# Attention with projections, gated residuals, normalisation, token routing and expert layers

A Trainium2 kernel in raw Bass, and a series of changes to it. Each change is traced through the code, then its result is given.

Each stage is a `Phase` that owns its SBUF and PSUM tensors and its semaphores, and clears those semaphores behind a barrier when it ends. In `attention` a `Plan` cuts the units into jobs of 256 queries and steps of two key blocks, and each engine walks the same step numbers with a fixed lag. The tensor engine computes score blocks for the row maxima, scores and weighted values in PSUM, the scalar engine exponentiates into a ring of three `probs` slots, and the Pool engine sums some blocks for the denominator. The vector engine reduces maxima and takes reciprocals, Pool multiplies, and the sync engine moves the data by DMA. Within a phase, order between engines comes only from counted semaphore waits, with rings such as `both`, `inv` and `y` reused `DEEP` jobs later.

## The inputs

The reference program's inputs, by name, type and shape:

~~~text
x: float32 [2, 1024, 512]
ctx_512: float32 [2, 2048, 256]
g_xattn: float32 [2]
g_ffn: float32 [2]
L0_xattn_Wk: float32 [512, 512]
L0_xattn_bk: float32 [512]
L0_xattn_Wq: float32 [512, 512]
L0_xattn_bq: float32 [512]
L0_xattn_Wv: float32 [512, 512]
L0_xattn_bv: float32 [512]
L0_xattn_Wck: float32 [256, 512]
L0_xattn_bck: float32 [512]
L0_xattn_Wcq: float32 [512, 512]
L0_xattn_bcq: float32 [512]
L0_xattn_Wcv: float32 [256, 512]
L0_xattn_bcv: float32 [512]
L0_xattn_Wp: float32 [512, 512]
L0_xattn_bp: float32 [512]
L0_ffn_Ws: float32 [512, 8]
L0_ffn_bs: float32 [8]
L0_ffn_W1: float32 [8, 512, 2048]
L0_ffn_b1: float32 [8, 2048]
L0_ffn_W2: float32 [8, 2048, 512]
L0_ffn_b2: float32 [8, 512]
L1_xattn_Wq: float32 [512, 512]
L1_xattn_bq: float32 [512]
L1_xattn_Wk: float32 [256, 512]
L1_xattn_bk: float32 [512]
L1_xattn_Wv: float32 [256, 512]
L1_xattn_bv: float32 [512]
L1_xattn_Wo: float32 [512, 512]
L1_xattn_bo: float32 [512]
L1_ffn_Wr: float32 [512, 8]
L1_ffn_W1: float32 [8, 512, 2048]
L1_ffn_b1: float32 [8, 2048]
L1_ffn_W2: float32 [8, 2048, 512]
L1_ffn_b2: float32 [8, 512]
~~~

## The kernel

This version passes the check below. Parts that the changes do not touch are left out, as marked.

~~~python
from contextlib import ExitStack
import concourse.bass as bass
import numpy as np
from concourse import mybir
F32 = mybir.dt.float32
F32R = mybir.dt.float32r
BF16 = mybir.dt.bfloat16
FP16 = mybir.dt.float16
I32 = mybir.dt.int32
ALU = mybir.AluOpType
ACT = mybir.ActivationFunctionType
AX = mybir.AxisListType
P = 128
B, T, D = 2, 1024, 512
TC, CC = 2048, 256
HEADS, HD = 16, 32
GH = P // HD
NG = HEADS // GH
UNITS = B * NG
BLK = 512
N = B * T
NTILE = N // P
E, F = 8, 2048
FT = F // P
SCALE = float(np.float32(1.0 / np.sqrt(HD)))
EPS = 1e-5
LOW = -1e30
DMA = 16
class Phase:
    def __init__(self, nc, name):
        self.nc, self.name, self.stack, self.sems = nc, name, ExitStack(), []
    def __enter__(self):
        self.stack.__enter__()
        return self
    def __exit__(self, *what):
        if self.sems and what[0] is None and self.name != "keep":
            numbers = sorted(s.num for s in self.sems)
            runs = [n for n in numbers if n - 1 not in numbers]
            for first, after in zip(runs, runs[1:] + [numbers[-1] + 1]):
                self.nc.all_engine_barrier(
                    sems_to_clear=range(first, max(n for n in numbers if n < after) + 1))
        return self.stack.__exit__(*what)
    def sb(self, name, shape, dtype=F32):
        return self.stack.enter_context(self.nc.sbuf_tensor(f"{self.name}_{name}", shape, dtype))
    def ps(self, name, shape=(P, BLK), dtype=F32):
        return self.stack.enter_context(self.nc.psum_tensor(f"{self.name}_{name}", list(shape), dtype))
    def sem(self, name):
        self.sems.append(self.stack.enter_context(self.nc.semaphore(f"{self.name}_{name}")))
        return self.sems[-1]
def constants(nc, keep, g_xattn, g_ffn):
# ... lines 51 to 56 left out
    with Phase(nc, "const") as ph:
# ... lines 58 to 61 left out
        with nc.Block() as block:
            @block.sync
            def _(sp):
                sp.dma_start(c["gates"][:, 0:2], g_xattn.partition_broadcast(P)).then_inc(loaded, DMA)
                sp.dma_start(c["gates"][:, 2:4], g_ffn.partition_broadcast(P)).then_inc(loaded, DMA)
# ... lines 67 to 82 left out
            def _(dve):
                dve.wait_ge(made, 1)
                dve.tensor_copy(c["identr"][:, :], c["ident"][:, :])
                dve.tensor_copy(c["maskq"][:, :], tri[:, 0, :])
                dve.tensor_copy(c["maskk"][:, :], tri[:, 1, :])
                dve.tensor_copy(c["lowerb"][:, :], tri[:, 2, :])
                dve.tensor_copy(c["onesb"][:, :], c["onesf"][:, :])
                dve.tensor_copy(c["slot"][:, :], sloti[:, :]).then_inc(done, 1)
                dve.wait_ge(done, 1)
            @block.scalar
            def _(act):
                act.wait_ge(loaded, 2 * DMA)
                act.activation(c["tanhg"][:, :], c["gates"][:, :], ACT.Tanh).then_inc(ends, 1)
                act.wait_ge(ends, 1)
    return c
def project(nc, name, c, src, tokens, width, norm, rows_out, cols_out):
    C, NT, J = width // P, BLK // P, tokens // BLK
    units = 4 * (len(rows_out) + len(cols_out))
    n_rows = 4 * len(rows_out)
    RING = 4
    PAIRS = B * J // 2
    NORM_AT = 2 if units > 4 else 0
    TURN_AT = max(units // 2, 3)
    with Phase(nc, name) as ph:
# ... lines 107 to 133 left out
        def loop(eng, body):
            with eng.Fori(0, PAIRS - 1) as i:
                for par in range(2):
                    body(i * 2 + par, par, False)
            for par in range(2):
                body(2 * PAIRS - 2 + par, par, par == 1)
        with nc.Block() as block:
            @block.sync
            def _(sp):
# ... lines 143 to 172 left out
                for s in range(RING):
                    sp.wait_ge(stored[s], DMA * whole[s] * B * J + 1)
            @block.gpsimd
            def _(pool):
                pool.dma_start(xin[:, :, :], src[0:BLK, :].rearrange("(t p) d -> p t d", p=P)).then_inc(x_in, DMA)
                with pool.Fori(1, B * J) as i:
                    pool.wait_ge(x_used, i)
                    pool.sem_inc(x_asked, 1)
                    pool.dma_start(xin[:, :, :], src[bass.ds(i * BLK, BLK), :].rearrange("(t p) d -> p t d", p=P)
                                   ).then_inc(x_in, DMA)
            @block.tensor
            def _(pe):
                def turn_tokens(i):
                    pe.wait_ge(normed, i + 1)
                    for ch in range(C):
                        pe.wait_ge(xT_ready, i * C + (ch + 1))
                        for t in range(NT):
                            mm = pe.transpose(turn[ch % 2][:, t * P:(t + 1) * P], xn[:, t, ch * P:(ch + 1) * P],
                                              c["ident"][:, :])
                        mm.then_inc(turned, 1)
# ... lines 193 to 218 left out
            def _(act):
                def deviation(i):
                    if norm:
                        act.wait_ge(var_ready, i + 1)
                        act.activation(std[:, :], mv[:, :, 1], ACT.Sqrt, bias=c["eps"][:, :]).then_inc(std_ready, 1)
                def turned_high(i, par, first=False):
                    for ch in range(C):
                        act.wait_ge(turned, i * C + (ch + 1))
                        if not first and ch == 0:
                            act.wait_ge(product, (i - 1) * units + 1)
                        act.activation(xH[par][:, ch, :], turn[ch % 2][:, :], ACT.Copy).then_inc(x_high, 1)
                def body(i, par, last):
                    for k in range(units):
                        if k == NORM_AT and not last:
                            deviation(i + 1)
                        if k == TURN_AT and not last:
                            turned_high(i + 1, 1 - par)
                        if k >= n_rows:
                            continue
                        act.wait_ge(product, i * units + (k + 2))
                        act.wait_ge(stored[k % RING], i * (DMA * whole[k % RING]) + (DMA * before[k] + 1))
                        act.activation(high[:, k % RING, :], bank[k % RING][:, :], ACT.Identity,
                                       bias=br[:, k // 4, k % 4:k % 4 + 1]).then_inc(split_high, 1)
# ... lines 242 to 250 left out
            def _(dve):
# ... lines 252 to 254 left out
                def prepare(i, first=False):
                    dve.wait_ge(x_in, i * DMA + DMA)
                    if norm:
# ... lines 258 to 265 left out
                        dve.wait_ge(std_ready, i + 1)
                        dve.reciprocal(rstd[:, :], std[:, :]).then_inc(chain, 1)
                        dve.wait_ge(chain, i * links + 2)
                        if not first:
                            dve.wait_ge(turned, i * C)
                        for t in range(NT):
                            op = dve.tensor_scalar(xn[:, t, :], xin[:, t, :], mv[:, t, 0:1], rstd[:, t:t + 1],
                                                   ALU.subtract, ALU.mult)
                        op.then_inc(normed, 1)
                        dve.wait_ge(normed, i + 1)
                        dve.sem_inc(x_used, 1)
                    else:
                        dve.sem_inc(normed, 1)
                def turned_low(i, par):
                    for ch in range(C):
                        dve.wait_ge(x_high, i * C + (ch + 1))
                        dve.tensor_tensor(xL[par][:, ch, :], turn[ch % 2][:, :], xH[par][:, ch, :].bitcast(F32),
                                          ALU.subtract).then_inc(xT_ready, 1)
                    if not norm:
                        dve.sem_inc(x_used, 1)
                def body(i, par, last):
                    rows = 0
                    for k in range(units):
# ... lines 289 to 293 left out
                        if k < n_rows:
                            rows += 1
                            dve.wait_ge(split_high, i * n_rows + rows)
                            dve.scalar_tensor_tensor(out=lowp[:, s, :], in0=bank[s][:, :],
                                                     scalar=br[:, k // 4, k % 4:k % 4 + 1],
                                                     in1=high[:, s, :].bitcast(F32), op0=ALU.add,
                                                     op1=ALU.subtract).then_inc(evacuated, 1)
                        else:
                            dve.wait_ge(product, i * units + (k + 2))
                            dve.wait_ge(stored[s], i * (DMA * whole[s]) + (DMA * before[k] + 1))
                            dve.tensor_tensor(vout[:, s, :], bank[s][:, :], bc[:, (k - n_rows) // 4, :],
                                              ALU.add).then_inc(evacuated, 1)
# ... lines 306 to 314 left out
QB = 256
STEP = 2
LEAD = 4
BUFS, TOPS, ROWS_DEEP = 2, 4, 10
class Unit:
    def __init__(self, keys, causal, q_src, k_src, v_src, y_dst, row):
        self.keys, self.causal, self.row = keys, causal, row
        self.q_src, self.k_src, self.v_src, self.y_dst = q_src, k_src, v_src, y_dst
class Job:
    def __init__(self, unit, u, qb, first):
        self.unit, self.u, self.qb, self.first = unit, u, qb, first
        if unit.causal:
            d = 2 * qb
            self.blocks = [(kb, 0, False) for kb in range(d)] + [(d, 0, True), (d + 1, P, True)]
        else:
            self.blocks = [(kb, 0, False) for kb in range(unit.keys // P)]
        self.steps = len(self.blocks) // STEP
        self.last = first + self.steps - 1
        self.groups = []
        for t in range(QB // P):
            n = (qb * (QB // P) + t + 1) * P if unit.causal else unit.keys
            self.parts = -(-n // BLK)
            for part in range(self.parts):
                cols = min(BLK, n - part * BLK)
                self.groups.append((t, part, cols, unit.causal and part == self.parts - 1))
        whole = [kb for kb, n0, masked in self.blocks if not masked]
        inner = [kb for kb in whole if kb < len(self.blocks) - 3]
        self.pooled = [kb for kb in inner if kb < 2 or kb % 2 == 0] if len(inner) > 2 else []
    def adds(self, step=None):
        below = [kb for kb in self.pooled if step is None or kb < step * STEP]
        return max(0, len(below) - 1)
class Plan:
    def __init__(self, units):
        self.units, self.jobs, n = units, [], 0
        for u, unit in enumerate(units):
            for qb in range(T // QB):
                self.jobs.append(Job(unit, u, qb, n))
                n += self.jobs[-1].steps
        self.steps = n
        self.job_of = [j for j, job in enumerate(self.jobs) for _ in range(job.steps)]
        self.first_of = [min(j.first for j in self.jobs if j.u == u) for u in range(len(units))]
        self.last_of = [max(j.last for j in self.jobs if j.u == u) for u in range(len(units))]
        self.groups = [(j, g) for j, job in enumerate(self.jobs) for g in range(len(job.groups))]
        self.groups_before = [sum(len(x.groups) for x in self.jobs[:j]) for j in range(len(self.jobs) + 1)]
# ... lines 359 to 381 left out
        assert done == len(due)
        self.item, self.turn_item, k = {}, [0] * len(self.jobs), 0
        for j in self.turn_at[-1]:
            self.turn_item[j], k = k, k + 1
        for m in range(n):
            for i in range(3):
                self.item[m, i], k = k, k + 1
            for j in self.turn_at[m]:
                self.turn_item[j], k = k, k + 1
            self.item[m, 3], k = k, k + 1
        self.items = k
        self.unit_groups = [max(self.groups_before[j + 1] for j, x in enumerate(self.jobs) if x.u == u)
                            for u in range(len(units))]
    def free(self, k, m):
        j = self.groups[k][0]
        job = self.jobs[j]
        if job.u >= BUFS and (len(self.unit_max_at) <= job.u - BUFS or m < self.unit_max_at[job.u - BUFS] + 5):
            return False
        if j >= ROWS_DEEP and m <= self.jobs[j - ROWS_DEEP].last:
            return False
        return j < TOPS or m > self.turns[j - TOPS]
    def place(self, k, m):
        self.groups_at[m].append(k)
        j = self.groups[k][0]
        if k + 1 < self.groups_before[j + 1]:
# ... lines 407 to 412 left out
        self.turns.append(turn)
        self.max_at.append(m)
        if j + 1 == len(self.jobs) or self.jobs[j + 1].u > self.jobs[j].u:
            self.unit_max_at.append(m)
    def adds(self, m):
        done = sum(x.adds() for x in self.jobs if x.last < m)
        return done + sum(x.adds(m - x.first) for x in self.jobs if x.first < m <= x.last)
    def ends(self, m):
        j = self.job_of[m]
        return j if self.jobs[j].last == m else None
def attention(nc, name, c, units):
    plan = Plan(units)
    jobs, N_STEPS, N_JOBS = plan.jobs, plan.steps, len(plan.jobs)
    KEYS = max(u.keys for u in units)
    RING, SC, DEEP = 3, 3, 6
    ROWS = GH * QB // P
    with Phase(nc, name) as ph:
        KS = [ph.sb(f"keys{b}", [P, GH, KEYS], F32R) for b in range(BUFS)]
        QS = [ph.sb(f"queries{b}", [P, GH, T], F32R) for b in range(BUFS)]
        VS = [ph.sb(f"values{b}", [P, KEYS // P, P]) for b in range(BUFS)]
        KN = [ph.sb(f"keysn{b}", [P, KEYS], F32R) for b in range(BUFS)]
        QN = [ph.sb(f"queriesn{b}", [P, T], F32R) for b in range(BUFS)]
        probs = ph.sb("probs", [P, RING, STEP, GH, QB])
        psums = ph.sb("psums", [P, 2, GH, QB])
        parts = [ph.sb(f"parts{d}", [P, GH, QB // P, KEYS // BLK]) for d in range(ROWS_DEEP)]
        top = ph.sb("top", [P, TOPS, ROWS])
        topT = ph.sb("topT", [ROWS, TOPS, P], F32R)
        both = [ph.sb(f"both{d}", [P, 2, QB]) for d in range(DEEP)]
        inv = [ph.sb(f"inv{d}", [P, QB]) for d in range(DEEP)]
        y = [ph.sb(f"y{d}", [P, QB]) for d in range(DEEP)]
        sc = ph.ps("sc", (P, SC, BLK))
        mx = ph.ps("mx", (P, GH, BLK))
        acc = ph.ps("acc", (P, 2, QB))
        (scored, exped, valued, max_ready, max_read, top_ready, job_done, drained, normed, added,
         ones_set) = (ph.sem(x) for x in ("scored", "exped", "valued", "max_ready", "max_read", "top_ready",
                                          "job_done", "drained", "normed", "added", "ones_set"))
        flat_in = [ph.sem(f"flat_in{b}") for b in range(BUFS)]
        stack_in = [ph.sem(f"stack_in{b}") for b in range(BUFS)]
        row_set = [ph.sem(f"row_set{d}") for d in range(ROWS_DEEP)]
        inverted = [ph.sem(f"inverted{d}") for d in range(DEEP)]
        y_out = [ph.sem(f"y_out{d}") for d in range(DEEP)]
        FLAT, STACK, ROW, PIECES = 2, 10, QB // P, 4
        def load_flat(sp, u, piece):
            unit, b = units[u], u % BUFS
            if piece == 0:
                sp.dma_start(KN[b][:, 0:unit.keys].bitcast(F32), unit.k_src[unit.row, :, 0, :]).then_inc(flat_in[b], DMA)
            else:
                sp.dma_start(QN[b][:, :].bitcast(F32), unit.q_src[unit.row, :, 0, :]).then_inc(flat_in[b], DMA)
        def load_stack(sp, u, piece):
            unit, b = units[u], u % BUFS
            row, t = piece % 3, unit.keys // P // 4
            if piece < 3:
                half = (0, 1, 0)[row]
                sp.dma_start(KS[b][row * HD:(row + 1) * HD, :, 0:unit.keys].bitcast(F32),
                             unit.k_src[unit.row, :, half, :].rearrange("(h d) n -> d h n", d=HD)
                             ).then_inc(stack_in[b], DMA)
            elif piece < 6:
                half = (0, 0, 1)[row]
                sp.dma_start(QS[b][row * HD:(row + 1) * HD, :, :].bitcast(F32),
                             unit.q_src[unit.row, :, half, :].rearrange("(h d) n -> d h n", d=HD)
                             ).then_inc(stack_in[b], DMA)
            else:
                k0 = (piece - 6) * t
                sp.dma_start(VS[b][:, k0:k0 + t, :],
                             unit.v_src[unit.row, k0 * P:(k0 + t) * P, :].rearrange("(t p) f -> p t f", p=P)
                             ).then_inc(stack_in[b], DMA)
        with nc.Block() as block:
            @block.sync
            def _(sp):
                def set_row(j):
                    job = jobs[j]
                    sp.wait_ge(exped, plan.turn_item[j] + 1)
                    if job.u >= BUFS:
                        sp.wait_ge(valued, plan.last_of[job.u - BUFS] + 1)
                    q0 = job.qb * QB
                    for t in range(QB // P):
                        sp.dma_start(QS[job.u % BUFS][3 * HD:3 * HD + 1, :, q0 + t * P:q0 + (t + 1) * P].bitcast(F32),
                                     topT[t * GH:(t + 1) * GH, j % TOPS, :].bitcast(F32)
                                     ).then_inc(row_set[j % ROWS_DEEP], DMA)
                def store(j):
                    d, job = j % DEEP, jobs[j]
                    sp.wait_ge(normed, j + 1)
                    sp.dma_start(job.unit.y_dst[job.unit.row, :, job.qb * QB:(job.qb + 1) * QB], y[d][:, :]
                                 ).then_inc(y_out[d], DMA)
                for piece in range(FLAT):
                    load_flat(sp, 0, piece)
                for piece in range(STACK):
                    load_stack(sp, 0, piece)
                for piece in range(FLAT):
                    load_flat(sp, 1, piece)
                for j in plan.turn_at[-1]:
                    set_row(j)
                for piece in range(STACK):
                    load_stack(sp, 1, piece)
                for m in range(N_STEPS + 8):
                    if 0 <= m - 7 < N_STEPS and plan.ends(m - 7) is not None:
                        store(plan.ends(m - 7))
                    for j in plan.turn_at.get(m, ()):
                        set_row(j)
                    for u in range(len(units) - BUFS):
                        piece = m - max(plan.unit_max_at[u], 0) - 1
                        if 0 <= piece < FLAT:
                            sp.wait_ge(max_ready, plan.unit_groups[u])
                            load_flat(sp, u + BUFS, piece)
                        for piece in range(2 * (m - plan.last_of[u] - 1), 2 * (m - plan.last_of[u])):
                            if 0 <= piece < STACK:
                                sp.wait_ge(valued, plan.last_of[u] + 1)
                                load_stack(sp, u + BUFS, piece)
                for d in range(DEEP):
                    sp.wait_ge(y_out[d], DMA * len(range(d, N_JOBS, DEEP)))
            @block.gpsimd
            def _(pool):
                for b in range(BUFS):
                    pool.memset(KS[b][3 * HD:3 * HD + 1, :, :].bitcast(F32), 1.0).then_inc(ones_set, 1)
                pool.wait_ge(ones_set, BUFS)
                def normalize(j):
                    d = j % DEEP
                    pool.wait_ge(inverted[d], PIECES * (j // DEEP + 1))
                    if j >= DEEP:
                        pool.wait_ge(y_out[d], DMA * (j // DEEP))
                    pool.tensor_tensor(y[d][:, :], both[d][:, 0, :], inv[d][:, :], ALU.mult).then_inc(normed, 1)
                for m in range(N_STEPS + 8):
                    if 0 <= m - 6 < N_STEPS and plan.ends(m - 6) is not None:
                        normalize(plan.ends(m - 6))
                    if m >= N_STEPS:
                        continue
                    j = plan.job_of[m]
                    job, s = jobs[j], m - jobs[j].first
                    here = [kb for kb in job.pooled if kb // STEP == s]
                    k = plan.adds(m)
                    ps = psums[:, j % 2, :, :]
                    for kb in here:
                        at = probs[:, m % RING, kb % STEP, :, :]
                        if kb == job.pooled[0]:
                            continue
                        pool.wait_ge(exped, plan.item[m, 2 * (kb % STEP) + 1] + 1)
                        if kb == job.pooled[1]:
                            if j >= 2:
                                pool.wait_ge(job_done, j - 1)
                            pool.tensor_tensor(ps, probs[:, m % RING, 0, :, :], at, ALU.add).then_inc(added, 1)
                        else:
                            pool.wait_ge(added, k)
                            pool.tensor_tensor(ps, ps, at, ALU.add).then_inc(added, 1)
                        k += 1
            @block.tensor
            def _(pe):
                def maxima(k):
                    j, g = plan.groups[k]
                    job, (t, part, cols, masked) = jobs[j], jobs[j].groups[g]
                    b = job.u % BUFS
                    if job.qb == 0 and g == 0:
                        pe.wait_ge(flat_in[b], FLAT * DMA * (job.u // BUFS + 1))
                    if k:
                        pe.wait_ge(max_read, k)
                    q0 = (job.qb * (QB // P) + t) * P
                    for h in range(GH):
                        rows_h = slice(h * HD, (h + 1) * HD)
                        mm = pe.matmul(mx[:, h, 0:cols], QN[b][rows_h, q0:q0 + P],
                                       KN[b][rows_h, part * BLK:part * BLK + cols], start=True, stop=True)
                    if masked:
                        for h in range(GH):
                            mm = pe.matmul(mx[:, h, cols - P:cols], c["identr"][:, :], c["maskq"][:, :],
                                           start=False, stop=True, skip_group_check=True)
                    mm.then_inc(max_ready, 1)
                def turn(j):
                    item = plan.turn_item[j]
                    pe.wait_ge(top_ready, j + 1)
                    if item >= SC:
                        pe.wait_ge(exped, item - SC + 1)
                    pe.transpose(sc[0:ROWS, item % SC, 0:P], top[:, j % TOPS, :], c["ident"][:, :]).then_inc(scored, 1)
                def scores(m, i):
                    j, item = plan.job_of[m], plan.item[m, i]
                    job = jobs[j]
                    b = job.u % BUFS
                    if m == job.first and i == 0:
                        if job.qb == 0:
                            pe.wait_ge(ones_set, min(job.u + 1, BUFS))
                            pe.wait_ge(stack_in[b], STACK * DMA * (job.u // BUFS + 1))
                        pe.wait_ge(row_set[j % ROWS_DEEP], ROW * DMA * (j // ROWS_DEEP + 1))
                    if item >= SC:
                        pe.wait_ge(exped, item - SC + 1)
                    kb, n0, masked = job.blocks[(m - job.first) * STEP + i // 2]
                    for half in range(2):
# ... lines 596 to 599 left out
                        if masked:
                            mm = pe.matmul(out[:, n0:n0 + P], c["identr"][:, :], c["maskk"][:, :],
                                           start=False, stop=True, skip_group_check=True)
                    mm.then_inc(scored, 1)
                def values(m):
                    j = plan.job_of[m]
                    job = jobs[j]
                    b = job.u % BUFS
                    pe.wait_ge(exped, plan.item[m, 3] + 1)
                    if m == job.first and j:
                        pe.wait_ge(drained, j)
                    here = job.blocks[(m - job.first) * STEP:(m - job.first + 1) * STEP]
                    for i, (kb, n0, _) in enumerate(here):
# ... lines 613 to 616 left out
                    for i, (kb, n0, _) in enumerate(here):
                        if kb in job.pooled:
                            continue
                        for h in range(GH):
                            mm = pe.matmul(acc[h * HD:(h + 1) * HD, 1, n0:], c["onesf"][:, 0:HD],
                                           probs[:, m % RING, i, h, n0:], start=False, stop=False,
                                           skip_group_check=True)
                    mm.then_inc(valued, 1)
                    if m == job.last:
                        if job.pooled:
                            pe.wait_ge(added, plan.adds(m + 1))
                            for h in range(GH):
                                mm = pe.matmul(acc[h * HD:(h + 1) * HD, 1, :], c["onesf"][:, 0:HD],
                                               psums[:, j % 2, h, :], start=False, stop=True, skip_group_check=True)
                            mm.then_inc(job_done, 1)
                        else:
                            pe.wait_ge(valued, m + 1)
                            pe.sem_inc(job_done, 1)
                for k in plan.groups_at[-1]:
                    maxima(k)
                for j in plan.turn_at[-1]:
                    turn(j)
                for m in range(N_STEPS + 1):
                    if m < N_STEPS:
                        scores(m, 0)
                        scores(m, 1)
                        for k in plan.groups_at[m]:
                            maxima(k)
                        scores(m, 2)
                    if m:
                        values(m - 1)
                    if m < N_STEPS:
                        for j in plan.turn_at[m]:
                            turn(j)
                        scores(m, 3)
            @block.scalar
            def _(act):
                def turned(j):
                    item = plan.turn_item[j]
                    act.wait_ge(scored, item + 1)
                    if j >= TOPS:
                        act.wait_ge(row_set[(j - TOPS) % ROWS_DEEP], ROW * DMA * ((j - TOPS) // ROWS_DEEP + 1))
                    act.activation(topT[:, j % TOPS, :], sc[0:ROWS, item % SC, 0:P], ACT.Copy, scale=-1.0
                                   ).then_inc(exped, 1)
                def exponent(m, i):
                    job, item = jobs[plan.job_of[m]], plan.item[m, i]
                    _, n0, _ = job.blocks[(m - job.first) * STEP + i // 2]
                    if m >= RING and i == 0:
                        act.wait_ge(valued, m - RING + 1)
                        if plan.adds(m - RING + 1):
                            act.wait_ge(added, plan.adds(m - RING + 1))
                    act.wait_ge(scored, item + 1)
                    heads = slice(2 * (i % 2), 2 * (i % 2) + 2)
                    act.activation(probs[:, m % RING, i // 2, heads, n0:],
                                   sc[:, item % SC, :].rearrange("p (h q) -> p h q", q=QB)[:, :, n0:],
                                   ACT.Exp, scale=SCALE).then_inc(exped, 1)
                def drain(j):
                    d = j % DEEP
                    act.wait_ge(job_done, j + 1)
                    if j >= DEEP:
                        act.wait_ge(normed, j - DEEP + 1)
                    act.activation(both[d][:, :, :], acc[:, :, :], ACT.Copy).then_inc(drained, 1)
                for j in plan.turn_at[-1]:
                    turned(j)
                for m in range(N_STEPS + 1):
                    if m < N_STEPS:
                        for i in range(3):
                            exponent(m, i)
                    if m and plan.ends(m - 1) is not None:
                        drain(plan.ends(m - 1))
                    if m < N_STEPS:
                        for j in plan.turn_at[m]:
                            turned(j)
                        exponent(m, 3)
            @block.vector
            def _(dve):
                def reduce(k):
                    j, g = plan.groups[k]
                    t, part, cols, _ = jobs[j].groups[g]
                    dve.wait_ge(max_ready, k + 1)
                    dve.tensor_reduce(parts[j % ROWS_DEEP][:, :, t, part], mx[:, :, 0:cols], AX.X, ALU.max
                                      ).then_inc(max_read, 1)
                    if g == len(jobs[j].groups) - 1:
                        dve.wait_ge(max_read, k + 1)
                        if j >= TOPS:
                            dve.wait_ge(exped, plan.turn_item[j - TOPS] + 1)
                        dve.tensor_reduce(top[:, j % TOPS, :].rearrange("p (t h) -> p h t", h=GH),
                                          parts[j % ROWS_DEEP][:, :, :, 0:jobs[j].parts], AX.X, ALU.max
                                          ).then_inc(top_ready, 1)
                def invert(j, piece):
                    d = j % DEEP
                    if piece == 0:
                        dve.wait_ge(drained, j + 1)
                        if j >= DEEP:
                            dve.wait_ge(normed, j - DEEP + 1)
                    q0 = piece * QB // PIECES
                    dve.reciprocal(inv[d][:, q0:q0 + QB // PIECES], both[d][:, 1, q0:q0 + QB // PIECES]
                                   ).then_inc(inverted[d], 1)
                for k in plan.groups_at[-1]:
                    reduce(k)
                for m in range(N_STEPS + 6):
                    if m < N_STEPS:
                        for k in plan.groups_at[m]:
                            reduce(k)
                    for piece in range(PIECES):
                        if 0 <= m - 2 - piece < N_STEPS and plan.ends(m - 2 - piece) is not None:
                            invert(plan.ends(m - 2 - piece), piece)
def out_stage(nc, name, c, yT, w_out, b_out, gate, res, dst, xn_dst, w_router, b_router, logits):
    C, NT, J = D // P, BLK // P, T // BLK
    with Phase(nc, name) as ph:
        wo = ph.sb("wo", [P, C, D])
        bo = ph.sb("bo", [P, D])
        wr = ph.sb("wr", [P, C, E])
        br = ph.sb("br", [P, E])
        yin = [ph.sb(f"yin{n}", [P, C, BLK]) for n in range(len(yT))]
        yt = ph.sb("yt", [P, C, BLK]) if len(yT) > 1 else yin[0]
        y_ready = ph.sem("y_ready")
        xres = ph.sb("xres", [P, NT, D])
        xnew = ph.sb("xnew", [P, NT, D])
# ... lines 736 to 752 left out
        BLOCKS = B * J
        with nc.Block() as block:
            @block.sync
            def _(sp):
# ... lines 757 to 759 left out
                if b_router is not None:
                    sp.dma_start(br[:, :], b_router.partition_broadcast(P)).then_inc(weights, DMA)
                def rows(tensor, i):
                    return tensor[i * BLK:(i + 1) * BLK, :].rearrange("(t p) d -> p t d", p=P)
                for i in range(BLOCKS + 1):
                    if i < BLOCKS:
# ... lines 766 to 774 left out
                        if i > 0:
                            sp.wait_ge(sum_ready, i)
                        sp.dma_start(xres[:, :, :], rows(res, i)).then_inc(res_in, DMA)
                    if i > 0:
                        sp.wait_ge(sum_ready, i)
                        sp.dma_start(rows(dst, i - 1), xnew[:, :, :]).then_inc(x_stored, DMA)
                        sp.wait_ge(xn_ready, i)
                        sp.dma_start(rows(xn_dst, i - 1), xn[:, :, :]).then_inc(xn_stored, DMA)
                sp.wait_ge(x_stored, DMA * BLOCKS)
                sp.wait_ge(xn_stored, DMA * BLOCKS)
# ... lines 785 to 820 left out
            def _(act):
                with act.Fori(0, BLOCKS) as i:
                    act.wait_ge(var_ready, i + 1)
                    act.activation(std[:, :], mv[:, :, 1], ACT.Sqrt, bias=c["eps"][:, :]).then_inc(std_ready, 1)
            @block.vector
            def _(dve):
# ... lines 827 to 832 left out
                def add_heads(i, first=False):
                    if len(yT) > 1:
                        dve.wait_ge(y_in, i * (len(yT) * DMA) + len(yT) * DMA)
                        if not first:
                            dve.wait_ge(product, i * NT)
                        dve.tensor_tensor(yt[:, :, :], yin[0][:, :, :], yin[1][:, :, :], ALU.add
                                          ).then_inc(y_ready, 1)
                def add_bias(i):
                    for t in range(NT):
                        dve.wait_ge(product, i * NT + t + 1)
                        op = dve.tensor_tensor(tmp[:, t, :], bank[t][:, :], bo[:, :], ALU.add)
                    op.then_inc(banks_read, 1)
                def residual_and_norm(i, first=False):
# ... lines 846 to 849 left out
                    dve.scalar_tensor_tensor(out=xnew[:, :, :], in0=tmp[:, :, :], scalar=gate, in1=xres[:, :, :],
                                             op0=ALU.mult, op1=ALU.add).then_inc(sum_ready, 1)
                    dve.wait_ge(sum_ready, i + 1)
                    for t in range(NT):
# ... lines 854 to 860 left out
                    dve.wait_ge(std_ready, i + 1)
                    dve.reciprocal(rstd[:, :], std[:, :]).then_inc(rstd_ready, 1)
                    dve.wait_ge(rstd_ready, i + 1)
                    if not first:
# ... lines 865 to 869 left out
                def copy_turned(i):
                    for ch in range(C):
                        dve.wait_ge(turned, i * C - C + ch + 1)
                        dve.tensor_copy(xT[:, ch, :], turn[ch % 2][:, :]).then_inc(xT_ready, 1)
                    dve.wait_ge(routed, i)
                    dve.tensor_tensor(logits[:, bass.ds(i * NT - NT, NT), :], lg[:, :, :],
                                      br[:, :].unsqueeze(1).to_broadcast([P, NT, E]), ALU.add).then_inc(copied, 1)
                add_heads(0, True)
                add_bias(0)
# ... lines 879 to 890 left out
def route(nc, name, c, logits, k, gate, index, weight):
    ST = k // P
    NV = 5
    ROUNDS = 15
# ... lines 895 to 921 left out
        def over_tokens(tile):
            return tile.unsqueeze(1).to_broadcast([P, NTILE, E])
        def over_experts(tile):
            return tile.unsqueeze(2).to_broadcast([P, NTILE, E])
        with nc.Block() as block:
            @block.gpsimd
            def _(pool):
                pool.iota(digit[:, :, :], pattern=[[1, 4], [0, E]], base=0, channel_multiplier=0)
                pool.iota(tok[:, 0, :], pattern=[[0, NTILE]], base=0, channel_multiplier=1)
                pool.iota(tok[:, 1, :], pattern=[[1, NTILE]], base=0, channel_multiplier=0).then_inc(numbered, 1)
            @block.scalar
            def _(act):
                act.wait_ge(max_off, 1)
                act.activation(prob[:, :, :], rest[:, :, :], ACT.Exp).then_inc(expd, 1)
# ... lines 936 to 960 left out
                def link(op):
                    links[0] += 1
                    op.then_inc(chain, 1)
                    dve.wait_ge(chain, links[0])
# ... lines 965 to 1037 left out
def experts(nc, name, c, xn, acc, index, weight, k, w1, b1, w2, b2, gelu):
    ST, C = k // P, D // P
    UP = 2 if ST > 2 else 4
    PART = 4
    HALF = FT // PART
    CHUNKS = 2 * HALF
    RING, GF = 4, 2 * BLK // k
    AHEAD = RING - 1
    TURNS = {HALF + 1: range(0, C // 2), HALF + 2: range(C // 2, C)}
    with Phase(nc, name) as ph:
# ... lines 1048 to 1074 left out
        def each(eng, body):
            with eng.Fori(0, E - 1) as e:
                body(e, False)
            body(E - 1, True)
        def ahead(e, m, last):
            if m + AHEAD < CHUNKS:
                return e, m + AHEAD
            return (None, None) if last else (e + 1, m + AHEAD - CHUNKS)
        with nc.Block() as block:
# ... lines 1084 to 1102 left out
            def _(pool):
# ... lines 1104 to 1113 left out
                def body(e, last):
                    if not last:
                        gather(e + 1)
                    for st in range(ST):
                        pool.wait_ge(y_ready, e * ST + (st + 1))
                        pool.sem_inc(asked, 1)
                        pool.indirect_dma_start(acc, bass.IndirectOffsetOnAxis(ap=idx_out[:, st:st + 1], axis=0),
                                                yo[:, st, :], None, compute_op=ALU.add).then_inc(scattered, DMA)
                        pool.wait_ge(scattered, e * (ST * DMA) + (st + 1) * DMA)
                        pool.sem_inc(added, 1)
# ... lines 1124 to 1127 left out
                def turn_tokens(e, chs=range(C)):
                    pe.wait_ge(gathered, e * (ST * DMA) + ST * DMA)
                    for ch in chs:
                        pe.wait_ge(xT_ready, e * C + (ch + 1))
                        for st in range(ST):
                            mm = pe.transpose(turn[ch % 2][:, st * P:(st + 1) * P], xg[:, st, ch * P:(ch + 1) * P],
                                              c["ident"][:, :])
                        mm.then_inc(turned, 1)
# ... lines 1136 to 1188 left out
                def turned_high(e, chs=range(C), first=False):
                    for ch in chs:
                        act.wait_ge(turned, e * C + (ch + 1))
                        if ch == 0 and not first:
                            act.wait_ge(raised, e * FT)
                        act.activation(xH[:, ch, :], turn[ch % 2][:, 0:k], ACT.Copy).then_inc(x_high, 1)
# ... lines 1195 to 1214 left out
            def _(dve):
# ... lines 1216 to 1219 left out
                def take_index(e, first=False):
                    if not first:
                        dve.wait_ge(gathered, e * (ST * DMA))
                    dve.tensor_copy(idx[:, :], index[:, bass.ds(e, 1), :].rearrange("p e s -> p (e s)")
                                    ).then_inc(idx_ready, 1)
                def split_low(e, m):
                    dve.wait_ge(high_made, e * CHUNKS + (m + 1))
                    dve.tensor_tensor(wL[:, m % RING, :], raw[:, m % RING, :], wH[:, m % RING, :].bitcast(F32),
                                      ALU.subtract).then_inc(low_made, 1)
                def turned_low(e, chs=range(C)):
                    for ch in chs:
                        dve.wait_ge(x_high, e * C + (ch + 1))
                        dve.tensor_tensor(xL[:, ch, :], turn[ch % 2][:, 0:k], xH[:, ch, :].bitcast(F32),
                                          ALU.subtract).then_inc(xT_ready, 1)
                def body(e, last):
                    for m in range(CHUNKS):
# ... lines 1236 to 1240 left out
                        if m == HALF:
                            dve.wait_ge(added, e * ST + 1)
                            dve.tensor_copy(idx_out[:, :],
                                            index[:, bass.ds(e, 1), :].rearrange("p e s -> p (e s)"))
# ... lines 1245 to 1268 left out
def program(nc, x, ctx_512, g_xattn, g_ffn, L0_xattn_Wk, L0_xattn_bk, L0_xattn_Wq, L0_xattn_bq, L0_xattn_Wv,
# ... lines 1270 to 1276 left out
    def scratch(name, *shape):
        return nc.dram_tensor(name, shape, F32).ap()
# ... lines 1279 to 1313 left out
INPUTS = ['x', 'ctx_512', 'g_xattn', 'g_ffn', 'L0_xattn_Wk', 'L0_xattn_bk', 'L0_xattn_Wq', 'L0_xattn_bq',
# ... lines 1315 to 1319 left out
def kernel(**inputs):
# ... lines 1321 to 1326 left out
    for name in INPUTS:
        a = _np.ascontiguousarray(inputs[name])
        arrays[f"in_{name}_dram"] = a
        args.append(nc.dram_tensor(f"in_{name}_dram", a.shape, _mybir.dt.from_np(a.dtype),
                                   kind="ExternalInput").ap())
    args.append(nc.dram_tensor("out_0_dram", (B, T, D), _mybir.dt.float32, kind="ExternalOutput").ap())
# ... lines 1333 to 1336 left out
~~~

## The check

Each version is built for the chip and then run in the instruction-level simulator with its race detector on. The run must end, and the outputs must be finite and agree with the reference within bounds. A version can fail by a data race (a PSUM bank conflict among them), a semaphore race, a deadlock, NaN or inf, wrong values, a read of memory that it has not written, or a refusal by the build. The simulator fills memory that was never written with NaN and refuses most reads of bytes that still belong to an earlier tile.

## Change 1, to the kernel above

This one passes the check and is taken as given; some later changes start from it.

~~~diff
--- before.py
+++ after.py
@@ -443,9 +443,9 @@
         sc = ph.ps("sc", (P, SC, BLK))
         mx = ph.ps("mx", (P, GH, BLK))
         acc = ph.ps("acc", (P, 2, QB))
-        (scored, exped, valued, max_ready, max_read, top_ready, job_done, drained, normed, added,
+        (scored, exped, valued, max_ready, max_read, top_ready, job_done, drained, inverted, normed, added,
          ones_set) = (ph.sem(x) for x in ("scored", "exped", "valued", "max_ready", "max_read", "top_ready",
-                                          "job_done", "drained", "normed", "added", "ones_set"))
+                                          "job_done", "drained", "inverted", "normed", "added", "ones_set"))
         flat_in = [ph.sem(f"flat_in{b}") for b in range(BUFS)]
         stack_in = [ph.sem(f"stack_in{b}") for b in range(BUFS)]
         row_set = [ph.sem(f"row_set{d}") for d in range(ROWS_DEEP)]
~~~

## Change 2, to the kernel above

~~~diff
--- before.py
+++ after.py
@@ -658,6 +658,16 @@
                         act.wait_ge(row_set[(j - TOPS) % ROWS_DEEP], ROW * DMA * ((j - TOPS) // ROWS_DEEP + 1))
                     act.activation(topT[:, j % TOPS, :], sc[0:ROWS, item % SC, 0:P], ACT.Copy, scale=-1.0
                                    ).then_inc(exped, 1)
+                def set_row(j):
+                    job = jobs[j]
+                    act.wait_ge(exped, plan.turn_item[j] + 1)
+                    if job.u >= BUFS:
+                        act.wait_ge(valued, plan.last_of[job.u - BUFS] + 1)
+                    q0 = job.qb * QB
+                    for t in range(QB // P):
+                        act.dma_start(QS[job.u % BUFS][3 * HD:3 * HD + 1, :, q0 + t * P:q0 + (t + 1) * P].bitcast(F32),
+                                      topT[t * GH:(t + 1) * GH, j % TOPS, :].bitcast(F32)
+                                      ).then_inc(row_set[j % ROWS_DEEP], DMA)
                 def exponent(m, i):
                     job, item = jobs[plan.job_of[m]], plan.item[m, i]
                     _, n0, _ = job.blocks[(m - job.first) * STEP + i // 2]
@@ -678,6 +688,7 @@
                     act.activation(both[d][:, :, :], acc[:, :, :], ACT.Copy).then_inc(drained, 1)
                 for j in plan.turn_at[-1]:
                     turned(j)
+                    set_row(j)
                 for m in range(N_STEPS + 1):
                     if m < N_STEPS:
                         for i in range(3):
~~~

The change defines a `set_row` in the scalar engine's program, which copies `topT` rows into `QS` by DMA, and calls it after each `turned(j)` of `plan.turn_at[-1]`. Two things are to be checked: whether all DMA writes to the same row of `QS` are ordered with each other and with its readers, and whether each threshold on `row_set` is reached only when that job's copies have landed.

`plan.turn_at[-1]` holds job 0, because the tensor engine meets `scores(0, 0)`, which waits on `row_set[0]`, directly after the turns of that list. The sync program runs `set_row(0)` for it, and the scalar program now does so too. Both copies with t = 0 write `QS[0]` at partition 96, columns 0 to 127 of four heads, from the same `topT` rows. Both wait for `exped` at `plan.turn_item[j] + 1`, which is 1, and neither waits on `row_set[0]`. One goes out on the SP queue, the other on the Activation queue. The Trainium skill's DMA page leaves only a waited completion semaphore to order two DMAs, so these two writes of `QS[0]` race.

Job 0 now adds 4 * 16 = 64 to `row_set[0]`, while `scores` waits for `ROW * DMA`, 32. The two t = 0 copies alone can supply 32 before t = 1 has landed. That second fault is met later, at the reader; the race exists once the second copy is issued. The duplicate bytes are equal, so on a chip it is the early count that can do harm.

Verdict: it fails with a data race.

Result: the version failed with a data race.

~~~text
RaceCondition: Single-core race (core 0)
WRITE(attn0_queries0) without proper synchronization with prior op WRITE(attn0_queries0) that updates attn0_row_set0 to 16, but this WRITE only waited on attn0_row_set0 >= 0. Both are SDMA packets (numbered per (queue, engine) ring, over the whole run, in the order their producers registered them): prior is packets on HWDGE queue of SP (qSPDynamicHW) engines 0,1,2,3 (#336 on engine 0); current is packets on HWDGE queue of Activation (qActDynamicHW) engines 0,1,2,3 (#0 on engine 0): different DMA queues, and nothing but a waited semaphore orders packets across queues. Remedy: wait the earlier D [cut]
[cut]
~~~

## Change 3, on top of change 1

~~~diff
--- before.py
+++ after.py
@@ -449,7 +449,6 @@
         flat_in = [ph.sem(f"flat_in{b}") for b in range(BUFS)]
         stack_in = [ph.sem(f"stack_in{b}") for b in range(BUFS)]
         row_set = [ph.sem(f"row_set{d}") for d in range(ROWS_DEEP)]
-        inverted = [ph.sem(f"inverted{d}") for d in range(DEEP)]
         y_out = [ph.sem(f"y_out{d}") for d in range(DEEP)]
         FLAT, STACK, ROW, PIECES = 2, 10, QB // P, 4
         def load_flat(sp, u, piece):
@@ -527,7 +526,7 @@
                 pool.wait_ge(ones_set, BUFS)
                 def normalize(j):
                     d = j % DEEP
-                    pool.wait_ge(inverted[d], PIECES * (j // DEEP + 1))
+                    pool.wait_ge(inverted, PIECES * (j + 1))
                     if j >= DEEP:
                         pool.wait_ge(y_out[d], DMA * (j // DEEP))
                     pool.tensor_tensor(y[d][:, :], both[d][:, 0, :], inv[d][:, :], ALU.mult).then_inc(normed, 1)
@@ -711,7 +710,7 @@
                             dve.wait_ge(normed, j - DEEP + 1)
                     q0 = piece * QB // PIECES
                     dve.reciprocal(inv[d][:, q0:q0 + QB // PIECES], both[d][:, 1, q0:q0 + QB // PIECES]
-                                   ).then_inc(inverted[d], 1)
+                                   ).then_inc(inverted, 1)
                 for k in plan.groups_at[-1]:
                     reduce(k)
                 for m in range(N_STEPS + 6):
~~~

The change removes the per-slot list `inverted`, so that `invert` increments one semaphore for all jobs and `normalize` waits for `PIECES * (j + 1)` on it. Two things are to be checked: whether that count implies that all four pieces of job `j` are in `inv[d]`, and whether `invert` rewrites a slot of `inv` only after `normalize` has read its earlier contents.

The vector loop runs `invert(j, piece)` at m = last + 2 + piece, and every call adds 1 to the shared `inverted`. With a causal unit first, job 0 has one step and job 1 has two, so their last steps are 0 and 2. Job 0's pieces 0 and 1 run at m = 2 and 3 and bring the count to 2. At m = 4 `piece` ascends: job 1's piece 0 makes 3, and job 0's piece 2 makes 4. `normalize(0)` waits for `PIECES * (j + 1)`, which is 4, and its other wait needs j >= `DEEP`. Job 0's piece 3, columns 192 to 255 of `inv[0]`, comes only at m = 5, behind that step's `reduce` calls and job 1's piece 1, as increment 6. The count does not imply four pieces of job 0.

Slot reuse is ordered: piece 0 waits for `normed` at `j - DEEP + 1`, and pieces 1 to 3 follow it in the vector engine's stream. The fault is the count. Pool multiplies by all 256 columns of `inv[0]` while the last 64 have never been written; a chip would multiply by leftover bytes.

Verdict: it reads memory that it has not written, or goes out of bounds.

Result: the version read memory that it had not written, or went out of bounds.

~~~text
RuntimeError: Attempt to read data for sbuf tensor attn0_inv0 (id: 102) accessed memory that's partially uninitialized
~~~

## Change 4, on top of change 1

~~~diff
--- before.py
+++ after.py
@@ -438,8 +438,11 @@
         top = ph.sb("top", [P, TOPS, ROWS])
         topT = ph.sb("topT", [ROWS, TOPS, P], F32R)
         both = [ph.sb(f"both{d}", [P, 2, QB]) for d in range(DEEP)]
-        inv = [ph.sb(f"inv{d}", [P, QB]) for d in range(DEEP)]
+        den = [ph.sb(f"den{d}", [P, GH * QB // P]) for d in range(DEEP)]
+        inv = [ph.sb(f"inv{d}", [P, GH * QB // P]) for d in range(DEEP)]
+        over = [ph.sb(f"over{d}", [P, QB]) for d in range(DEEP)]
         y = [ph.sb(f"y{d}", [P, QB]) for d in range(DEEP)]
+        rows = [nc.dram_tensor(f"{name}_rows{d}", (GH, QB), F32).ap() for d in range(DEEP)]
         sc = ph.ps("sc", (P, SC, BLK))
         mx = ph.ps("mx", (P, GH, BLK))
         acc = ph.ps("acc", (P, 2, QB))
@@ -449,9 +452,9 @@
         flat_in = [ph.sem(f"flat_in{b}") for b in range(BUFS)]
         stack_in = [ph.sem(f"stack_in{b}") for b in range(BUFS)]
         row_set = [ph.sem(f"row_set{d}") for d in range(ROWS_DEEP)]
-        inverted = [ph.sem(f"inverted{d}") for d in range(DEEP)]
-        y_out = [ph.sem(f"y_out{d}") for d in range(DEEP)]
-        FLAT, STACK, ROW, PIECES = 2, 10, QB // P, 4
+        den_in, inv_out, over_in, y_out = ([ph.sem(f"{x}{d}") for d in range(DEEP)] for x in
+                                           ("den_in", "inv_out", "over_in", "y_out"))
+        FLAT, STACK, ROW = 2, 10, QB // P
         def load_flat(sp, u, piece):
             unit, b = units[u], u % BUFS
             if piece == 0:
@@ -489,6 +492,19 @@
                         sp.dma_start(QS[job.u % BUFS][3 * HD:3 * HD + 1, :, q0 + t * P:q0 + (t + 1) * P].bitcast(F32),
                                      topT[t * GH:(t + 1) * GH, j % TOPS, :].bitcast(F32)
                                      ).then_inc(row_set[j % ROWS_DEEP], DMA)
+                def take_den(j):
+                    d = j % DEEP
+                    sp.wait_ge(drained, j + 1)
+                    sp.dma_start(den[d][:, :], both[d][0:P:HD, 1, :]).then_inc(den_in[d], DMA)
+                def put_inv(j):
+                    d = j % DEEP
+                    sp.wait_ge(inverted, j + 1)
+                    sp.dma_start(rows[d].rearrange("h (r q) -> (h r) q", r=HD), inv[d][:, :]).then_inc(inv_out[d], DMA)
+                def take_over(j):
+                    d = j % DEEP
+                    sp.wait_ge(inv_out[d], DMA * (j // DEEP + 1))
+                    sp.dma_start(over[d][:, :], rows[d].unsqueeze(1).to_broadcast([GH, HD, QB])
+                                 ).then_inc(over_in[d], DMA)
                 def store(j):
                     d, job = j % DEEP, jobs[j]
                     sp.wait_ge(normed, j + 1)
@@ -504,9 +520,10 @@
                     set_row(j)
                 for piece in range(STACK):
                     load_stack(sp, 1, piece)
-                for m in range(N_STEPS + 8):
-                    if 0 <= m - 7 < N_STEPS and plan.ends(m - 7) is not None:
-                        store(plan.ends(m - 7))
+                for m in range(N_STEPS + 10):
+                    for back, move in ((2, take_den), (5, put_inv), (6, take_over), (9, store)):
+                        if 0 <= m - back < N_STEPS and plan.ends(m - back) is not None:
+                            move(plan.ends(m - back))
                     for j in plan.turn_at.get(m, ()):
                         set_row(j)
                     for u in range(len(units) - BUFS):
@@ -527,13 +544,13 @@
                 pool.wait_ge(ones_set, BUFS)
                 def normalize(j):
                     d = j % DEEP
-                    pool.wait_ge(inverted[d], PIECES * (j // DEEP + 1))
+                    pool.wait_ge(over_in[d], DMA * (j // DEEP + 1))
                     if j >= DEEP:
                         pool.wait_ge(y_out[d], DMA * (j // DEEP))
-                    pool.tensor_tensor(y[d][:, :], both[d][:, 0, :], inv[d][:, :], ALU.mult).then_inc(normed, 1)
-                for m in range(N_STEPS + 8):
-                    if 0 <= m - 6 < N_STEPS and plan.ends(m - 6) is not None:
-                        normalize(plan.ends(m - 6))
+                    pool.tensor_tensor(y[d][:, :], both[d][:, 0, :], over[d][:, :], ALU.mult).then_inc(normed, 1)
+                for m in range(N_STEPS + 10):
+                    if 0 <= m - 8 < N_STEPS and plan.ends(m - 8) is not None:
+                        normalize(plan.ends(m - 8))
                     if m >= N_STEPS:
                         continue
                     j = plan.job_of[m]
@@ -703,24 +720,20 @@
                         dve.tensor_reduce(top[:, j % TOPS, :].rearrange("p (t h) -> p h t", h=GH),
                                           parts[j % ROWS_DEEP][:, :, :, 0:jobs[j].parts], AX.X, ALU.max
                                           ).then_inc(top_ready, 1)
-                def invert(j, piece):
+                def invert(j):
                     d = j % DEEP
-                    if piece == 0:
-                        dve.wait_ge(drained, j + 1)
-                        if j >= DEEP:
-                            dve.wait_ge(normed, j - DEEP + 1)
-                    q0 = piece * QB // PIECES
-                    dve.reciprocal(inv[d][:, q0:q0 + QB // PIECES], both[d][:, 1, q0:q0 + QB // PIECES]
-                                   ).then_inc(inverted[d], 1)
+                    dve.wait_ge(den_in[d], DMA * (j // DEEP + 1))
+                    if j >= DEEP:
+                        dve.wait_ge(inv_out[d], DMA * (j // DEEP))
+                    dve.reciprocal(inv[d][:, :], den[d][:, :]).then_inc(inverted, 1)
                 for k in plan.groups_at[-1]:
                     reduce(k)
                 for m in range(N_STEPS + 6):
                     if m < N_STEPS:
                         for k in plan.groups_at[m]:
                             reduce(k)
-                    for piece in range(PIECES):
-                        if 0 <= m - 2 - piece < N_STEPS and plan.ends(m - 2 - piece) is not None:
-                            invert(plan.ends(m - 2 - piece), piece)
+                    if 0 <= m - 5 < N_STEPS and plan.ends(m - 5) is not None:
+                        invert(plan.ends(m - 5))
 def out_stage(nc, name, c, yT, w_out, b_out, gate, res, dst, xn_dst, w_router, b_router, logits):
     C, NT, J = D // P, BLK // P, T // BLK
     with Phase(nc, name) as ph:
~~~

The change gathers denominators into a compact `den` tile, inverts them there, and spreads them through DRAM `rows` into `over` with three moves in the sync loop. Two things are to be checked: whether the layouts of `den`, `rows` and `over` return each reciprocal to its head and query, and whether the waits from `drained` to `normed` order every slot's reuse without a cycle between engines.

`both[d][0:P:HD, 1, :]` is 4 x 256 and `den[d]` 128 x 8, so partition 32h + r takes queries 8r to 8r + 7 of head h. `rows[d].rearrange("h (r q) -> (h r) q", r=HD)` stores the reciprocals in that order, and `to_broadcast([GH, HD, QB])` copies row h to partitions 32h to 32h + 31 of `over`. Each reciprocal returns to its head and query.

For job j the chain is `drained`, `den_in`, `inverted`, `inv_out`, `over_in`, `normed`, each DMA waited for at its full 16. `drain(j)` first waits for `normed` at j - 5, so job j - 6 has finished with `both`, `den`, `rows` and `over` of that slot; `invert` waits on `inv_out` and `normalize` on `y_out` for theirs.

Lags rise along the chain: `take_den` 2, `invert` and `put_inv` 5, `take_over` 6, `normalize` 8, `store` 9. Three of the chain's waits look back six jobs: `drain`, in iteration last + 1, needs Pool's iteration 8 past the end of job j - 6, `invert` needs the sync engine's iteration 5 past it, and `normalize` the sync engine's iteration 9 past it. Six consecutive jobs span at least 26 steps, so those iterations are earlier. `set_row` now shares the sync engine with these waits, but `turn(j)` follows `scores(m, 0)` within a step, so `scores` needs it from an earlier sync iteration, and no cycle forms. The loop bounds cover every lag.

Verdict: it passes the check.

Result: the version passed the check.
